# A change to a kernel

A Trainium2 kernel in raw Bass. Each change is traced through the code before it is run; then its result is given, and at the end why.

## The reference

~~~python
import numpy as np
import jax
import jax.numpy as jnp
def _softmax(x, axis=-1):
    return jax.nn.softmax(x, axis=axis)
def _gelu(x):
    return jax.nn.gelu(x, approximate=True)
def _silu(x):
    return jax.nn.silu(x)
def _sigmoid(x):
    return jax.nn.sigmoid(x)
def _layernorm(x, axis=-1, eps=1e-05):
    m = jnp.mean(x, axis=axis, keepdims=True)
    v = jnp.var(x, axis=axis, keepdims=True)
    return (x - m) / jnp.sqrt(v + eps)
def _scatter_add(tgt, idx, src, axis=0):
    return tgt.at[idx].add(src)
def _segment_sum(src, seg, n):
    return jax.ops.segment_sum(src, seg, n)
kernel_name = 'mk_gnn_resnorm_d2_gnn_r32_5a5948'
def setup_inputs(seed: int=0):
    np.random.seed(seed)
    _w = jnp.asarray
    def _rec_inputs():
        import jax
        import jax.numpy as jnp
        _gk = jax.random.key(seed)
        x = -0.0009044 + 1 * jax.random.normal(jax.random.fold_in(_gk, 1), (3125, 32), jnp.float32)
        _s = jax.random.randint(jax.random.fold_in(_gk, 2), (50000,), 0, 3125, jnp.int32)
        _d = jax.random.randint(jax.random.fold_in(_gk, 3), (50000,), 0, 3125, jnp.int32)
        _loop = jnp.arange(3125, dtype=jnp.int32)
        src = jnp.concatenate([_s, _d, _loop])
        dst = jnp.concatenate([_d, _s, _loop])
        _o = jnp.argsort(dst, stable=True)
        src = src[_o]
        dst = dst[_o]
        edge_attr_16 = 0.000254156 + 0.999948 * jax.random.normal(jax.random.fold_in(_gk, 12), (103125, 16), jnp.float32)
        return (x, src, dst, edge_attr_16)
    x, src, dst, edge_attr_16 = _rec_inputs()
    def _L0_gnn_setup():
        import jax, jax.numpy as jnp
        import numpy as np
        N_NODES = 50000
        N_EDGES = 25000
        NODE_D, EDGE_D = (32, 16)
        FLOW_IN, FLOW_H, FLOW_OUT = (2 * NODE_D + EDGE_D, 64, 64)
        NODE_H, NODE_OUT = (64, 32)
        def _mlp(h, W1, b1, W2, b2):
            h = jax.nn.relu(h @ W1 + b1)
            return h @ W2 + b2
        key = jax.random.key(seed)
        ks = jax.random.split(key, 8)
        return {'x': jax.random.normal(ks[0], (N_NODES, NODE_D), dtype=jnp.float32), 'edge_index': jax.random.randint(ks[1], (2, N_EDGES), 0, N_NODES, dtype=jnp.int64), 'edge_attr': jax.random.normal(ks[2], (N_EDGES, EDGE_D), dtype=jnp.float32), 'Wf1': jax.random.normal(ks[3], (FLOW_IN, FLOW_H), dtype=jnp.float32) * (1.0 / np.sqrt(FLOW_IN)), 'bf1': jnp.zeros((FLOW_H,), dtype=jnp.float32), 'Wf2': jax.random.normal(ks[4], (FLOW_H, FLOW_OUT), dtype=jnp.float32) * (1.0 / np.sqrt(FLOW_H)), 'bf2': jnp.zeros((FLOW_OUT,), dtype=jnp.float32), 'Wn1': jax.random.normal(ks[5], (FLOW_OUT, NODE_H), dtype=jnp.float32) * (1.0 / np.sqrt(FLOW_OUT)), 'bn1': jnp.zeros((NODE_H,), dtype=jnp.float32), 'Wn2': jax.random.normal(ks[6], (NODE_H, NODE_OUT), dtype=jnp.float32) * (1.0 / np.sqrt(NODE_H)), 'bn2': jnp.zeros((NODE_OUT,), dtype=jnp.float32)}
    _L0_gnn_all = _L0_gnn_setup()
    _L0_gnn_in = {k: v for k, v in _L0_gnn_all.items() if k in ('Wf1', 'bf1', 'Wf2', 'bf2', 'Wn1', 'bn1', 'Wn2', 'bn2')}
    del _L0_gnn_all
    def _L1_gnn_setup():
        import jax, jax.numpy as jnp
        import numpy as np
        N = 3125
        E = 50000
        F_IN = 32
        F_OUT = 32
        key = jax.random.key(seed)
        k1, k2, k3, k4, k5 = jax.random.split(key, 5)
        x = jax.random.normal(k1, (N, F_IN), dtype=jnp.float32)
        edge_src = jax.random.randint(k2, (E,), 0, N, dtype=jnp.int32)
        edge_dst = jax.random.randint(k3, (E,), 0, N, dtype=jnp.int32)
        bound = 1.0 / np.sqrt(2 * F_IN)
        W = jax.random.uniform(k4, (2 * F_IN, F_OUT), minval=-bound, maxval=bound, dtype=jnp.float32)
        b = jax.random.uniform(k5, (F_OUT,), minval=-bound, maxval=bound, dtype=jnp.float32)
        return {'x': x, 'W': W, 'b': b, 'edge_src': edge_src, 'edge_dst': edge_dst}
    _L1_gnn_all = _L1_gnn_setup()
    _L1_gnn_in = {k: v for k, v in _L1_gnn_all.items() if k in ('W', 'b')}
    del _L1_gnn_all
    return {'x': x, 'src': src, 'dst': dst, 'edge_attr_16': edge_attr_16, 'L0_gnn_Wf1': _L0_gnn_in['Wf1'], 'L0_gnn_bf1': _L0_gnn_in['bf1'], 'L0_gnn_Wf2': _L0_gnn_in['Wf2'], 'L0_gnn_bf2': _L0_gnn_in['bf2'], 'L0_gnn_Wn1': _L0_gnn_in['Wn1'], 'L0_gnn_bn1': _L0_gnn_in['bn1'], 'L0_gnn_Wn2': _L0_gnn_in['Wn2'], 'L0_gnn_bn2': _L0_gnn_in['bn2'], 'L1_gnn_W': _L1_gnn_in['W'], 'L1_gnn_b': _L1_gnn_in['b']}
def reference(x, src, dst, edge_attr_16, L0_gnn_Wf1, L0_gnn_bf1, L0_gnn_Wf2, L0_gnn_bf2, L0_gnn_Wn1, L0_gnn_bn1, L0_gnn_Wn2, L0_gnn_bn2, L1_gnn_W, L1_gnn_b):
    import jax
    import jax.numpy as jnp
    def _L0_gnn_ref(x, edge_index, edge_attr, Wf1, bf1, Wf2, bf2, Wn1, bn1, Wn2, bn2):
        import jax, jax.numpy as jnp
        import numpy as np
        N_NODES = 50000
        N_EDGES = 25000
        NODE_D, EDGE_D = (32, 16)
        FLOW_IN, FLOW_H, FLOW_OUT = (2 * NODE_D + EDGE_D, 64, 64)
        NODE_H, NODE_OUT = (64, 32)
        def _mlp(h, W1, b1, W2, b2):
            h = jax.nn.relu(h @ W1 + b1)
            return h @ W2 + b2
        past, future = (edge_index[0], edge_index[1])
        x_p = x[past]
        x_f = x[future]
        flow_fwd = jnp.concatenate([x_f, x_p, edge_attr], axis=1)
        flow_bwd = jnp.concatenate([x_p, x_f, edge_attr], axis=1)
        flow_total_in = jnp.concatenate([flow_fwd, flow_bwd], axis=0)
        flow_processed = _mlp(flow_total_in, Wf1, bf1, Wf2, bf2)
        dest = jnp.concatenate([future, past], axis=0)
        flow_total = jax.ops.segment_sum(flow_processed, dest, num_segments=x.shape[0])
        return _mlp(flow_total, Wn1, bn1, Wn2, bn2)
    def _L1_gnn_ref(x, W, b, edge_src, edge_dst):
        import jax, jax.numpy as jnp
        import numpy as np
        N = 3125
        E = 50000
        F_IN = 32
        F_OUT = 32
        n = x.shape[0]
        msgs = x[edge_src]
        summed = jax.ops.segment_sum(msgs, edge_dst, num_segments=n)
        cnt = jax.ops.segment_sum(jnp.ones_like(edge_dst, dtype=x.dtype), edge_dst, num_segments=n)
        neigh_mean = summed / jnp.maximum(cnt, 1.0)[:, None]
        h = jnp.concatenate([x, neigh_mean], axis=1)
        return jax.nn.relu(h @ W + b)
    edge_index = jnp.stack([src, dst])
    x = _layernorm(x + _L0_gnn_ref(x, edge_index, edge_attr_16, L0_gnn_Wf1, L0_gnn_bf1, L0_gnn_Wf2, L0_gnn_bf2, L0_gnn_Wn1, L0_gnn_bn1, L0_gnn_Wn2, L0_gnn_bn2), axis=-1)
    x = _layernorm(x + _L1_gnn_ref(x, L1_gnn_W, L1_gnn_b, src, dst), axis=-1)
    return x
_drawn_inputs = setup_inputs
def setup_inputs(seed=0):
    import zlib
    import numpy as np
    out = dict(_drawn_inputs(seed))
    spreads = {'L0_gnn_bf1': (0.0, 0.1),
     'L0_gnn_bf2': (0.0, 0.1),
     'L0_gnn_bn1': (0.0, 2.0),
     'L0_gnn_bn2': (0.0, 2.0)}
    factors = {}
    for name, (base, spread) in spreads.items():
        noise = np.random.default_rng([zlib.crc32(name.encode()), seed]).standard_normal(out[name].shape)
        drawn = base * np.exp(spread * noise) if base else spread * noise
        out[name] = jnp.asarray(drawn.astype(out[name].dtype))
    for name, factor in factors.items():
        out[name] = (out[name] * factor).astype(out[name].dtype)
    return out
~~~

## The kernel

This version passes the check below. Parts that the changes do not touch are left out, as marked.

~~~python
import concourse.bass as bass
from concourse import mybir
from contextlib import ExitStack
P = 128
N, F = 3125, 32
E, FE = 103125, 16
HID = 64
NB = 25
NP = NB * P
NPS = NP + P
PAD_NODE = N
TRASH = N + 1
CHUNKS = [(j, min(4, NB - j)) for j in range(0, NB, 4)]
G = 4
GS = 6
CS = G * GS
ES = CS * P
NS = -(-E // ES)
NG = NS * GS
EP = NS * ES
HW = HID + 1
SW = F + 1
# ... lines 23 to 37 stand in the diff
    u16, bf16 = mybir.dt.uint16, mybir.dt.bfloat16
    ALU, ACT, AX = mybir.AluOpType, mybir.ActivationFunctionType, mybir.AxisListType.X
    ds = bass.ds
    SRC, DST = 0, 1
    ctx = ExitStack()
    with ctx:
        def sb(name, shape, dt=fp32):
            return ctx.enter_context(nc.sbuf_tensor(name, shape, dt))
        def pb(name, shape):
            return ctx.enter_context(nc.psum_tensor(name, shape, fp32))
        def sem(name):
            return ctx.enter_context(nc.semaphore(name))
# ... lines 50 to 54 left out
        xn = sb("xn", [P, NB, F])
        xparts = sb("xparts", [P, NB, XW], bf16)
# ... lines 57 to 85 left out
        ident = sb("ident", [P, P])
# ... lines 87 to 96 left out
        xs = xs_room[0:XW, :]
# ... lines 98 to 100 left out
        flag = sb("flag", [1, 1], i32)
# ... lines 102 to 115 stand in the diff
        trash_shift = [sb(f"trash_shift{i}", [P, NS, CS]) for i in range(2)]
        base_before = sb("base_before", [P, NS + 1], i32)
        same = [sb("same_src", [P, R, G, P])[:, :, :, :], ring(R * G * 2 * HID, R, P)]
        earlier = sb("earlier", [P, G, P])
        dup = sb("dup", [P, G])
# ... lines 121 to 127 stand in the diff
        spare = [ends_bc[i][:, :, :].rearrange("p a e -> p (a e)").bitcast(fp32) for i in range(2)]
        def two(room, rows, at):
            return room[0:rows, at:at + 8 * P].rearrange("k (a n) -> k a n", a=2)
        nT, uT, fT = two(spare[0], 2 * F + 1, 0), two(spare[0], HID + 1, 8 * P), two(spare[0], HID, 16 * P)
        xT, hT = two(spare[1], F + 1, 0), two(spare[1], HW, 8 * P)
# ... lines 133 to 140 stand in the diff
        s_ends = sem("ends_in")
# ... lines 142 to 146 left out
        s_xTc = sem("xT_copied")
# ... lines 148 to 161 left out
        s_ea = [sem(f"ea_landed{r}") for r in range(R)]
# ... lines 163 to 169 stand in the diff
        s_T = sem("eaT_made")
        s_Tc = sem("eaT_copied")
# ... lines 172 to 178 left out
        s_one = sem("one_hots_made")
        s_xg = sem("features_gathered")
        s_xgc = sem("features_copied")
        s_one1 = sem("l1_one_hots_made")
        s_xg1 = sem("l1_features_gathered")
        s_xg1c = sem("l1_features_copied")
# ... lines 185 to 195 left out
        s_sqd = sem("sqrt_done")
# ... lines 197 to 203 stand in the diff
        s_sums1 = sem("l1_sums_ready")
# ... lines 205 to 210 left out
        W_DMAS = 2 * G + 2 + 1 + 1 + 2 + 2 + 2 * PARTS
# ... lines 212 to 218 stand in the diff
        @block.sync
        def _(sp):
            sp.wait_ge(s_zero, 1)
            sp.dma_start(xn[0:FULLX, :, :], x.rearrange("(p j) f -> p j f", j=NB)).then_inc(s_x, 16)
            cut0 = (NS - 1) * ES
            cut1 = cut0 + FULLE * CS
            for side, e in ((DST, dst), (SRC, src)):
# ... lines 226 to 245 left out
            def program(windows):
                if windows:
                    sp.wait_ge(s_tab, 32)
                def load_ea(n, s, g):
                    sp.wait_ge(s_T, n + 1)
                    cols = slice(g * G, (g + 1) * G)
                    if isinstance(s, int) and s == NS - 1:
                        first, rest = s * ES, min(G, RESTE - g * G)
                        sp.dma_start(ea_in[g % R][0:FULLE, :, :],
                                     ea[first:first + FULLE * CS, :].rearrange("(p c) f -> p c f", c=CS)[:, cols, :]).then_inc(s_ea[g % R], 16)
                        first += FULLE * CS + g * G
                        sp.dma_start(ea_in[g % R][FULLE:FULLE + 1, 0:rest, :],
                                     ea[first:first + rest, :].rearrange("(p c) f -> p c f", p=1)).then_inc(s_ea[g % R], 16)
# ... lines 259 to 261 left out
                def load_supertile(s):
                    if windows:
                        first = sp.value_load(base_i[0:1, ds(s, 1)], min_val=0, max_val=NP - P)
                        sp.dma_start(win_rows[:, ds(s % 2, 1), :].rearrange("p a f -> p (a f)"),
                                     row_table[DST][ds(first, P), :]).then_inc(s_win_in, 16)
                    for side in range(2):
                        sp.dma_start(ends_bc[side][:, ds(s % 2, 1), :].rearrange("p a e -> p (a e)"),
                                     bc_rows(side, s)).then_inc(s_bc[side], 16)
# ... lines 270 to 276 stand in the diff
                load_supertile(0)
# ... lines 278 to 286 left out
                again = SRC if windows else DST
                sp.wait_ge(s_n[7], NC)
                if windows:
                    sp.wait_ge(s_one, NS * NB)
                sp.dma_start(ends_bc[again][:, 0, :], bc_rows(again, 0)).then_inc(s_bc[again], 16)
                with sp.Fori(1, NS) as s:
                    if windows:
                        sp.wait_ge(s_one1, (s - 1) * NB + 1)
                    else:
                        sp.wait_ge(s_mask1, (s - 1) * GS + 1)
                    sp.dma_start(ends_bc[again][:, ds(s % 2, 1), :].rearrange("p a e -> p (a e)"), bc_rows(again, s)).then_inc(s_bc[again], 16)
                if not windows:
                    for t in range(G):
                        sp.wait_ge(s_put1[t], 16 * (1 + NG))
                        sp.dma_start(parts[:, t, :, 0:SW], nei_sum[t][0:NP, :].rearrange("(p j) f -> p j f", j=NB)).then_inc(s_parts1, 16)
# ... lines 302 to 310 left out
        def _(pool):
# ... lines 312 to 322 left out
            def program(windows):
                sides = (SRC,) if windows else (SRC, DST)
                if not windows:
                    for t in range(G):
                        pool.dma_start(nei_sum[t].rearrange("(p j) f -> p (j f)", p=P), zrow[:, 0:NPS // P * SW]).then_inc(s_put1[t], 16)
                    for t in range(G):
# ... lines 329 to 339 stand in the diff
                                .then_inc(s_got[side][o % depth][c], 16)
                def scatter(n, g):
# ... lines 342 to 346 left out
                    for j, side in enumerate(sides):
                        for c in range(G):
# ... lines 349 to 351 left out
                            pool.indirect_dma_start(
                                out=hid_sum[c], in_=sums[side][:, g % 2, c, :], in_offset=None,
                                out_offset=bass.IndirectOffsetOnAxis(ap=put_idx[side][g][:, c:c + 1], axis=0),
# ... lines 355 to 364 stand in the diff
                    if scatter:
                        scatter(s * GS + g, g)
                with pool.Fori(0, NS - 1) as s:
                    for g in range(GS):
                        step(s, g, gather, scatter)
                for g in range(GS):
                    step(NS - 1, g, gather, scatter)
# ... lines 372 to 381 stand in the diff
                            .then_inc(s_got1[o % depth][c], 16)
                def scatter1(n, g):
# ... lines 384 to 388 left out
                    for c in range(G):
                        pool.indirect_dma_start(
# ... lines 391 to 398 stand in the diff
                for g in range(GS):
                    step(NS - 1, g, gather1, None if windows else scatter1)
# ... lines 401 to 405 left out
        def _(act):
# ... lines 407 to 413 stand in the diff
                act.dma_start(Wends[0:F, (2 + k) * HID:(3 + k) * HID], Wf1[F * (1 - k):F * (2 - k), :]).then_inc(s_we, 16)
# ... lines 415 to 418 left out
            for q, (j0, nj) in enumerate(CHUNKS):
                if q + 1 < NC:
                    copy_xT(q + 1)
                if nj > 2:
                    act.wait_ge(s_rows, q + 1)
                    nc.scalar.activation(tables[:, j0 + 2:j0 + nj, :],
                                         (ps_pre[1], ps_dd[SRC][1])[q % 2][:, 0:(nj - 2) * 4 * HID]
                                         .rearrange("p (j f) -> p j f", f=4 * HID), ACT.Copy).then_inc(s_rowsa, 1)
# ... lines 427 to 429 left out
            for c in range(G):
                for k in range(2):
                    act.dma_start(Cblk[c * FE:(c + 1) * FE, c, k * HID:(k + 1) * HID], Wf1[2 * F:2 * F + FE, :]).then_inc(s_w, 16)
# ... lines 433 to 440 left out
            for side in range(2):
                for h in range(2):
                    act.wait_ge(s_endsT, 2 * side + h + 1)
                    nc.scalar.activation(ends_T[side][:, 4 * h:4 * h + 4, :],
                                         (ps_pre[0], ps_pre[1])[h][0:TC, :].rearrange("r (t p) -> r t p", t=4), ACT.Copy).then_inc(s_endsTc, 1)
            act.wait_ge(s_flag, 1)
            fast = act.value_load(flag[0:1, 0:1], min_val=0, max_val=1)
            def program(windows):
# ... lines 449 to 455 stand in the diff
                    if g in mine:
                        act.wait_ge(s_add, s * k_mine + mine.index(g) + 1)
                        before = pre_sum[:, g % 2, :]
                    else:
                        act.wait_ge(s_pre, n + 1)
                        before = ps_pre[g % 2][:, :]
                    nc.scalar.activation(
                        hid[:, g % 2, :, :].rearrange("p c (k f) -> p c k f", k=2)[:, :, :, 0:HID],
                        before.rearrange("p (c k f) -> p c k f", c=G, k=2), ACT.Relu).then_inc(s_hid, 1)
# ... lines 465 to 471 stand in the diff
                    for k, (to, scalars, others) in enumerate(jobs):
# ... lines 473 to 478 left out
                    last.then_inc(made, 1)
# ... lines 480 to 493 left out
                def copy_sums(n, g):
                    act.wait_ge(s_B, R + n + 1)
                    act.wait_ge(s_sums_free, n + 1)
                    for side in sides:
                        last = nc.scalar.activation(
                            sums[side][:, g % 2, :, :],
                            ps_dd[side][g % 2][:, 0:G * HW].rearrange("p (c f) -> p c f", c=G), ACT.Copy)
                    last.then_inc(s_sums, 1)
# ... lines 502 to 507 stand in the diff
                    more = not (isinstance(s, int) and g + 2 >= GS)
                    if windows and g == BY_PE[0] - 1:
                        copy_xs(s)
# ... lines 511 to 518 stand in the diff
                for g in range(GS):
                    step(NS - 1, g)
                for t in range(NC + 2):
                    if 1 <= t <= NC:
# ... lines 523 to 525 left out
                        nc.scalar.activation(fT[:, q % 2, 0:w], ps_dd[0][q % 2][0:HID, 0:w], ACT.Copy).then_inc(s_n[3], 1)
                    if 2 <= t:
# ... lines 528 to 530 left out
                        nc.scalar.activation(uT[0:HID, q % 2, 0:w], ps_dd[1][q % 2][0:HID, 0:w], ACT.Relu, bias=bn1s[:, 0:1]).then_inc(s_n[5], 1)
                act.wait_ge(s_sq, 1)
                nc.scalar.activation(stat[:, 2, :], stat[:, 1, :], ACT.Sqrt, bias=eps[:, 0:1], scale=1.0 / F).then_inc(s_sqd, 1)
                def masks1(n, s, g):
# ... lines 535 to 538 left out
                    else:
                        act.wait_ge(s_bc[DST], 16 * (s + 1 + NS))
                        equal([job_same(DST, s, g)], n, s_apart1, s_mask1, g % R)
                def copy_sums1(n, g):
                    act.wait_ge(s_B1, R + n + 1)
                    act.wait_ge(s_sums1_free, n + 1)
                    nc.scalar.activation(
                        sums[DST][:, g % 2, :, 0:SW],
                        ps_dd[DST][g % 2][:, 0:G * SW].rearrange("p (c f) -> p c f", c=G), ACT.Copy).then_inc(s_sums1, 1)
                def copy_xg(s):
                    act.wait_ge(s_xg1, HOT + (s + 1) * NB)
# ... lines 550 to 556 stand in the diff
                masks1(1, 0, 1)
                def step1(s, g):
                    n = s * GS + g
                    if windows and g == BY_PE[0] - 1:
# ... lines 561 to 563 left out
                    if not (isinstance(s, int) and g + 2 >= GS):
# ... lines 565 to 570 left out
                for q, (j0, nj) in enumerate(CHUNKS):
                    act.wait_ge(s_m[3], q + 1)
                    nc.scalar.activation(nT[0:2 * F, q % 2, 0:nj * P], ps_pre[q % 2][0:2 * F, 0:nj * P], ACT.Copy).then_inc(s_m[4], 1)
# ... lines 574 to 580 left out
        def _(dve):
# ... lines 582 to 606 left out
            v.tensor_scalar(ident[:, :], row_no[:, :], col_no[:, 0:1], None, ALU.is_equal).then_inc(s_const, 1)
# ... lines 608 to 632 left out
            v.tensor_scalar(flag[:, :], ps_win[0:1, 0:1], -1.0, None, ALU.is_lt).then_inc(s_flag, 1)
# ... lines 634 to 639 left out
            split(xn).then_inc(s_xp, 1)
# ... lines 641 to 648 left out
            def program(windows):
                chain[0] = before
                sides = (SRC,) if windows else (SRC, DST)
                mine, depth = plan(windows)
                k_mine = len(mine)
# ... lines 654 to 661 left out
                def rows(small):
# ... lines 663 to 681 left out
                def window_T(n, s, g):
                    if windows:
                        dve.wait_ge(s_bc[DST], 16 * (s + 1))
# ... lines 685 to 687 left out
                def add(n, s, g):
                    o = mine.index(g)
                    dve.wait_ge(s_pre, n + 1)
                    for side in sides:
                        for c in range(G):
                            dve.wait_ge(s_got[side][o % depth][c], 16 * (s * (k_mine // depth) + o // depth + 1))
# ... lines 694 to 701 left out
                def flush(s, signal, sums_of, ready, need):
                    first = dve.value_load(base_before[0:1, ds(s, 1)], min_val=0, max_val=NP - P)
                    dve.wait_ge(ready, need)
                    for whole, bank, width in sums_of:
                        last = v.tensor_tensor(whole[0:width, ds(first, P)], whole[0:width, ds(first, P)], bank[0:width, 0:P], ALU.add)
                    last.then_inc(signal, 1)
                def one_hots(s, piece, again, used, made):
# ... lines 709 to 721 stand in the diff
                        copy_idx(s, o, which, signal)
                    elif not (isinstance(s, int) and s == NS - 1):
                        copy_idx(s + 1, o - k_mine, which, signal)
                for o in range(depth):
                    copy_idx(0, o, sides, s_idx)
                window_T(0, 0, 0)
# ... lines 728 to 734 stand in the diff
                    if more:
                        window_T(n + 1, s + (g + 1) // GS, (g + 1) % GS)
                    if g in mine:
                        add(n, s, g)
                        next_idx(s, g, sides, s_idx)
                    if windows and g == 0:
                        flush(s, s_win_free, [(hid_win_sum, ps_win, HW)], s_B, R + s * GS)
# ... lines 742 to 759 left out
                for t in range(NC + 3):
                    if t < NC:
                        j0, nj = CHUNKS[t]
                        dve.wait_ge(s_n[0], t + 1)
                        v.tensor_tensor(hT[:, t % 2, 0:nj * P].rearrange("f (j p) -> f j p", j=nj),
                                        ps_pre[t % 2][0:HW, 0:nj * P].rearrange("f (j p) -> f j p", j=nj),
                                        hid_cols[:, j0:j0 + nj, :], ALU.add).then_inc(s_n[1], 1)
                    if t >= 3:
# ... lines 768 to 774 stand in the diff
                        return small.rearrange("p (j a) -> p j a", a=1).to_broadcast([P, NB, F])
# ... lines 776 to 790 left out
                def prep1(n, s, g):
# ... lines 792 to 796 left out
                    if not windows:
                        dve.wait_ge(s_mask1, n + 1)
                        dedup(DST, s, g, after).then_inc(s_prep1, 1)
                for o in range(depth):
                    copy_idx(0, o, (SRC,), s_idx1)
                prep1(0, 0, 0)
# ... lines 803 to 809 stand in the diff
                    if g + 1 < GS:
                        prep1(n + 1, s, g + 1)
                    elif not (isinstance(s, int) and s == NS - 1):
# ... lines 813 to 815 left out
                    ahead(s, g, NS, s_xg1, s_one1)
                    if g in mine:
# ... lines 818 to 825 left out
                if windows:
                    flush(NS, s_win1_free, win1_sums, s_B1, R + NG)
                    for h, (j0, nj) in enumerate(((0, 15), (15, 10))):
                        dve.wait_ge(s_m[0], h + 1)
                        v.tensor_copy(total[:, j0:j0 + nj, :],
                                      ps_pre[h][:, 0:nj * SW].rearrange("p (j f) -> p j f", j=nj)).then_inc(s_m[1], 1)
                else:
# ... lines 833 to 835 left out
                    v.tensor_tensor(total[:, :, :], parts[:, 0, :, 0:SW], parts[:, 2, :, 0:SW], ALU.add).then_inc(s_m[1], 2)
# ... lines 837 to 854 left out
        def _(pe):
            pe.wait_ge(s_const, 1)
            pe.wait_ge(s_x, 16)
# ... lines 858 to 864 stand in the diff
            for q, (j0, nj) in enumerate(CHUNKS):
                if q + 1 < NC:
                    x_T(q + 1)
                pe.wait_ge(s_xTc, q + 1)
# ... lines 869 to 871 left out
                for j in range(nj):
# ... lines 873 to 878 left out
            for side in range(2):
                pe.wait_ge(s_endsf, side + 1)
                for h in range(2):
                    if side:
                        pe.wait_ge(s_endsTc, h + 1)
                    for t in range(4):
                        first = (4 * h + t) * TC
# ... lines 886 to 888 left out
            nc.tensor.matmul(ps_win[0:1, 0:1], reach[:, 3:4], ones[:, 0:1], start=True, stop=True).then_inc(s_far, 1)
            pe.wait_ge(s_flag, 1)
            fast = pe.value_load(flag[0:1, 0:1], min_val=0, max_val=1)
            def program(windows):
# ... lines 893 to 896 left out
                def ea_T(n, s, g):
                    loads = s * (GS // R) + g // R + 1
                    if isinstance(s, int) and s == NS - 1:
                        loads += g // R + 1
                    pe.wait_ge(s_ea[g % R], 16 * loads)
                    if windows and g == 0:
# ... lines 903 to 916 stand in the diff
                        for c in range(G):
                            last = nc.tensor.matmul(ps_pre[g % 2][:, c * 2 * HID:(c + 1) * 2 * HID], in_winT[:, g % R, c, :],
                                                    win_rows[:, ds(s % 2, 1), :].rearrange("p a f -> p (a f)"),
                                                    start=False, stop=c == G - 1 and not by_pe)
                    if by_pe:
                        pe.wait_ge(s_xgc, s * len(BY_PE) + BY_PE.index(g) + 1)
                        for c in range(G):
                            e0 = (BY_PE.index(g) * G + c) * P
# ... lines 925 to 949 stand in the diff
                            pe.wait_ge(s_win_free, s + 1)
                        for c in range(G):
                            nc.tensor.matmul(ps_win[0:HW, 0:P], hid[:, g % 2, c, 0:HW], in_win[:, g % R, c, :],
                                             start=g == 0 and c == 0, stop=g == GS - 1 and c == G - 1)
                    for side in sides:
                        for c in range(G):
                            h0 = HW * (1 - side)
                            last = nc.tensor.matmul(ps_dd[side][g % 2][:, c * HW:(c + 1) * HW], same[side][:, g % R, c, :],
# ... lines 958 to 960 left out
                if windows:
                    pe.wait_ge(s_xp, 1)
                    pe.sem_inc(s_xg, HOT)
                    pe.sem_inc(s_xg1, HOT)
# ... lines 965 to 971 stand in the diff
                    if g + 1 < GS:
# ... lines 973 to 984 stand in the diff
                for s in (NS - 2, NS - 1):
# ... lines 986 to 988 left out
                for t in range(NC + 3):
                    if t < NC:
                        j0, nj = CHUNKS[t]
# ... lines 992 to 994 left out
                    if 1 <= t <= NC:
# ... lines 996 to 998 left out
                        nc.tensor.matmul(ps_dd[0][q % 2][0:HID, 0:w], Wf2b[:, :], hT[:, q % 2, 0:w], start=True, stop=True).then_inc(s_n[2], 1)
                    if 2 <= t <= NC + 1:
# ... lines 1001 to 1003 left out
                        nc.tensor.matmul(ps_dd[1][q % 2][0:HID, 0:w], Wn1s[:, :], fT[:, q % 2, 0:w], start=True, stop=True).then_inc(s_n[4], 1)
                    if t >= 3:
                        q = t - 3
                        pe.wait_ge(s_n[5], q + 1)
# ... lines 1008 to 1014 stand in the diff
# ... lines 1015 to 1017 left out
                    if g not in mine:
                        turn = BY_PE.index(g)
                        pe.wait_ge(s_xg1c, s * len(BY_PE) + turn + 1)
# ... lines 1021 to 1026 left out
                    for c in range(G):
                        pe.wait_ge(s_got1[o % depth][c], 16 * (s * (len(mine) // depth) + o // depth + 1))
                    for c in range(G):
                        if windows:
                            last = nc.tensor.matmul(ps_win[0:SW, 0:P], got1[:, o % depth, c, :], in_win[:, g % R, c, :],
                                                    start=o == 0 and c == 0, stop=g == mine[-1] and c == G - 1)
                        else:
                            last = nc.tensor.matmul(ps_dd[DST][g % 2][:, c * SW:(c + 1) * SW], same[DST][:, g % R, c, :],
                                                    got1[:, o % depth, c, :], start=True, stop=True)
                    last.then_inc(s_B1, 1)
                if windows:
# ... lines 1038 to 1049 stand in the diff
                for g in range(GS):
                    step1(NS - 1, g)
                if windows:
# ... lines 1053 to 1055 left out
                    for h, (j0, nj) in enumerate(((0, 15), (15, 10))):
# ... lines 1057 to 1062 left out
                def cat_T(q):
                    j0, nj = CHUNKS[q]
# ... lines 1065 to 1083 left out
_OUTS = [((N, F), 'float32')]
def kernel(**inputs):
# ... lines 1086 to 1100 left out
    got = tuple(r.results[0][f"out_{i}_dram"] for i in range(len(_OUTS)))
    return got[0]
~~~

## The check

Each version is built for the chip and then run in the instruction-level simulator with its race detector on. The run must end, and the outputs must be finite and agree with the reference within bounds. A version can fail by a data race, a semaphore race, a deadlock, NaN or inf, wrong values, a read of memory that it has not written, or a refusal by the build. The simulator fills memory that was never written with NaN and refuses most reads of bytes that still belong to an earlier tile.

## Change 1, to the kernel above

~~~diff
--- before.py
+++ after.py
@@ -23,15 +23,17 @@
 R = 3
 PARTS = 3
 XW = PARTS * F
-BY_PE = (4, 5)
+BY_PE = (3, 4, 5)
 WIDE = len(BY_PE) * G * P
-HOT = 12
-PIECES = {GS - 1: range(0, 7), 0: range(7, 13), 1: range(13, 19), 2: range(19, NB)}
+HOT = 8
+PIECES = {3: range(0, 5), 4: range(5, 10), 5: range(10, 15), 0: range(15, 20), 1: range(20, NB)}
+EARLY = (3, 4, 5)
 TC = 102
 EPS = 1e-5
 FULLX = N // NB
 ELAST = E - (NS - 1) * ES
 FULLE, RESTE = ELAST // CS, ELAST % CS
+assert NB % HOT == 1
 assert TRASH + P <= NPS and FULLX * NB == N and NS * CS % TC == 0
 def build(nc, x, src, dst, ea, Wf1, bf1, Wf2, bf2, Wn1, bn1, Wn2, bn2, W, b, out):
     fp32, i32, u32 = mybir.dt.float32, mybir.dt.int32, mybir.dt.uint32
@@ -102,14 +104,14 @@
         ends_bc = [sb(f"ends_bc{i}", [P, 2, ES], u16) for i in range(2)]
         ea_in = [sb(f"ea_in{r}", [P, G, FE]) for r in range(R)]
         win_rows = sb("win_rows", [P, 2, 2 * HID])
-        get_idx = [[sb(f"get_idx{i}_{r}", [P, G], u32) for r in range(4)] for i in range(2)]
+        get_idx = [[sb(f"get_idx{i}_{r}", [P, G], u32) for r in range(R)] for i in range(2)]
         put_idx = [[sb(f"put_idx{i}_{r}", [P, G], u32) for r in range(GS)] for i in range(2)]
         one_of = sb("one_of", [P, HOT, WIDE], bf16)
         no_hots = one_of[:, :, :].rearrange("p j e -> p (j e)").bitcast(fp32)
         def ring(at, depth, width):
             return no_hots[:, at:at + depth * G * width].rearrange("p (r c f) -> p r c f", r=depth, c=G)
-        got = [sb("got_src", [P, 4, G, 2 * HID])[:, :, :, :], ring(0, R, 2 * HID)]
-        got1 = sb("nei_rows", [P, 4, G, SW])
+        got = [sb("got_src", [P, R, G, 2 * HID])[:, :, :, :], ring(0, R, 2 * HID)]
+        got1 = sb("nei_rows", [P, R, G, SW])
         xg = sb("xg", [P, WIDE // P, XW + 1], bf16)
         in_win_b = sb("in_win_b", [P, len(BY_PE), G, P], bf16)
         apart = [sb(f"apart{i}", [P, G, P]) for i in range(4)]
@@ -121,7 +123,7 @@
         shift = sb("shift", [P, G])
         in_win = sb("in_win", [P, R, G, P])
         in_winT = sb("in_winT", [P, R, G, P])
-        eaT = sb("eaT", [G * FE, 2, P])
+        eaT = sb("eaT", [G * FE, R, P])
         pre_sum = sb("pre_sum", [P, 2, G * 2 * HID])
         hid = sb("hid", [P, 2, G, 2 * HW])
         sums = [sb("sums_src", [P, 2, G, HW])[:, :, :, :], ring(R * G * (2 * HID + P), 2, HW)]
@@ -133,8 +135,10 @@
         cat = zrow[:, 0:NB * 2 * F].rearrange("p (j f) -> p j f", j=NB)
         ps_pre = [pb(f"ps_pre{i}", [P, 512]) for i in range(2)]
         ps_dd = [[pb(f"ps_dd{i}_{j}", [P, 512]) for j in range(2)] for i in range(2)]
-        ps_eaT = pb("ps_eaT", [P, 512])
+        ps_more = pb("ps_more", [P, 512])
         ps_win = pb("ps_win", [P, 512])
+        ps_src = ps_dd[DST] + [ps_more]
+        EA_T = 512 - P
         s_w = sem("weights_in")
         s_we = sem("first_weights_in")
         s_x = sem("x_in")
@@ -163,7 +167,7 @@
         s_win_in = sem("win_rows_landed")
         s_bc = [sem(f"ends_bc_landed{i}") for i in range(2)]
         s_idx = sem("get_idx_ready")
-        s_got = [[[sem(f"got{i}_{r}_{c}") for c in range(G)] for r in range(4)] for i in range(2)]
+        s_got = [[[sem(f"got{i}_{r}_{c}") for c in range(G)] for r in range(R)] for i in range(2)]
         s_link = sem("prep_chain")
         s_winT = sem("window_T_ready")
         s_prep = sem("prep_ready")
@@ -197,7 +201,7 @@
         s_x1 = sem("x1_ready")
         s_x1t = sem("x1_table_written")
         s_idx1 = sem("l1_get_idx_ready")
-        s_got1 = [[sem(f"l1_got_{r}_{c}") for c in range(G)] for r in range(4)]
+        s_got1 = [[sem(f"l1_got_{r}_{c}") for c in range(G)] for r in range(R)]
         s_link1 = sem("l1_prep_chain")
         s_prep1 = sem("l1_prep_ready")
         s_B1 = sem("l1_rows_used")
@@ -212,7 +216,7 @@
         NC = len(CHUNKS)
         def plan(windows):
             mine = [g for g in range(GS) if not (windows and g in BY_PE)]
-            return mine, (4 if windows else 3)
+            return mine, R
         def bc_rows(side, s):
             return ends_list[side][ds(s * ES, ES)].rearrange("(a n) -> a n", a=1).to_broadcast([P, ES])
         block = ctx.enter_context(nc.Block())
@@ -270,7 +274,7 @@
                 def supertile(s, first=False):
                     for g in range(GS):
                         load_ea(s * GS + g, s, g)
-                        if g == 1 and not (isinstance(s, int) and s == NS - 1):
+                        if g == 3 and not (isinstance(s, int) and s == NS - 1):
                             sp.wait_ge(s_pre, s * GS + 1)
                             sp.wait_ge(s_prep, s * GS + 1)
                             load_supertile(s + 1)
@@ -329,11 +333,11 @@
                         pool.wait_ge(s_put1[t], 16)
                 mine, depth = plan(windows)
                 k_mine = len(mine)
-                def gather(m, o):
+                def gather(m, o, columns=range(G)):
                     pool.wait_ge(s_idx, m + 1)
                     pool.nop(nofuse=True)
                     for side in sides:
-                        for c in range(G):
+                        for c in columns:
                             pool.indirect_dma_start(
                                 out=got[side][:, o % depth, c, :], out_offset=None, in_=row_table[side],
                                 in_offset=bass.IndirectOffsetOnAxis(ap=get_idx[side][o % depth][:, c:c + 1], axis=0))\
@@ -355,10 +359,21 @@
                                 compute_op=ALU.add).then_inc(s_put[c], 16)
                 pool.sem_inc(s_sums_free, 1)
                 lead = depth - 1
-                for o in range(lead):
-                    gather(o, o)
+                halves = (range(0, G // 2), range(G // 2, G))
+                def first(gather):
+                    for o in range(lead):
+                        gather(o, o)
+                    if windows:
+                        gather(lead, lead, halves[0])
+                first(gather)
                 def step(s, g, gather, scatter):
-                    if g in mine:
+                    if windows:
+                        if g == 0:
+                            gather(s * k_mine + lead, lead, halves[1])
+                        elif not (isinstance(s, int) and s == NS - 1):
+                            o = (g - 1) // 2
+                            gather((s + 1) * k_mine + o, o, halves[(g - 1) % 2])
+                    elif g in mine:
                         o = mine.index(g)
                         if not (isinstance(s, int) and o + lead >= k_mine):
                             gather(s * k_mine + o + lead, (o + lead) % k_mine)
@@ -372,10 +387,10 @@
                 pool.wait_ge(s_x1t, 16)
                 if not windows:
                     pool.sem_inc(s_sums1_free, 1)
-                def gather1(m, o):
+                def gather1(m, o, columns=range(G)):
                     pool.wait_ge(s_idx1, m + 1)
                     pool.nop(nofuse=True)
-                    for c in range(G):
+                    for c in columns:
                         pool.indirect_dma_start(
                             out=got1[:, o % depth, c, 0:F], out_offset=None, in_=x1_table,
                             in_offset=bass.IndirectOffsetOnAxis(ap=get_idx[SRC][o % depth][:, c:c + 1], axis=0))\
@@ -391,8 +406,7 @@
                             out=nei_sum[c], in_=sums[DST][:, g % 2, c, 0:SW], in_offset=None,
                             out_offset=bass.IndirectOffsetOnAxis(ap=put_idx[DST][g][:, c:c + 1], axis=0),
                             compute_op=ALU.add).then_inc(s_put1[c], 16)
-                for o in range(lead):
-                    gather1(o, o)
+                first(gather1)
                 with pool.Fori(0, NS - 1) as s:
                     for g in range(GS):
                         step(s, g, gather1, None if windows else scatter1)
@@ -407,7 +421,7 @@
             def copy_xT(q):
                 act.wait_ge(s_xT, q + 1)
                 w = CHUNKS[q][1] * P
-                nc.scalar.activation(xT[0:F, q % 2, 0:w], (ps_eaT, ps_win)[q % 2][0:F, 0:w], ACT.Copy).then_inc(s_xTc, 1)
+                nc.scalar.activation(xT[0:F, q % 2, 0:w], (ps_more, ps_win)[q % 2][0:F, 0:w], ACT.Copy).then_inc(s_xTc, 1)
             both = Wf1[0:2 * F, :].rearrange("(k r) f -> r k f", k=2)
             act.dma_start(Wends[0:F, 0:2 * HID].rearrange("r (k f) -> r k f", k=2), both).then_inc(s_we, 16)
             for k in range(2):
@@ -449,7 +463,7 @@
                 sides = (SRC,) if windows else (SRC, DST)
                 def copy_eaT(n, g):
                     act.wait_ge(s_T, R + n + 1)
-                    nc.scalar.activation(eaT[:, g % 2, :], ps_eaT[0:G * FE, 0:P], ACT.Copy).then_inc(s_Tc, 1)
+                    nc.scalar.activation(eaT[:, g % R, :], ps_dd[SRC][(g + 1) % 2][0:G * FE, EA_T:512], ACT.Copy).then_inc(s_Tc, 1)
                 mine, depth = plan(windows)
                 k_mine = len(mine)
                 def relu(n, s, g):
@@ -465,7 +479,7 @@
                 def copy_xs(s):
                     act.wait_ge(s_xg, HOT + (s + 1) * NB)
                     for k in range(len(BY_PE)):
-                        nc.scalar.activation(xs[:, k * G * P:(k + 1) * G * P], ps_dd[DST][k][0:XW, :], ACT.Copy).then_inc(s_xgc, 1)
+                        nc.scalar.activation(xs[:, k * G * P:(k + 1) * G * P], ps_src[k][0:XW, :], ACT.Copy).then_inc(s_xgc, 1)
                 def col(side, s, g, c):
                     return ends_f[side][:, :].rearrange("p (s c) -> p s c", s=NS)[:, ds(s, 1), g * G + c:g * G + c + 1].rearrange("p a c -> p (a c)")
                 def equal(jobs, n, distance, made, room=0):
@@ -502,6 +516,7 @@
                 masks(0, 0, 0)
                 copy_eaT(0, 0)
                 copy_eaT(1, 1)
+                copy_eaT(2, 2)
                 masks(1, 0, 1)
                 def step(s, g):
                     n = s * GS + g
@@ -511,8 +526,9 @@
                     relu(n, s, g)
                     if more:
                         masks(n + 2, s + (g + 2) // GS, (g + 2) % GS)
-                        copy_eaT(n + 2, (g + 2) % GS)
                     copy_sums(n, g)
+                    if not (isinstance(s, int) and g + R >= GS):
+                        copy_eaT(n + R, g)
                 with act.Fori(0, NS - 1) as s:
                     for g in range(GS):
                         step(s, g)
@@ -550,7 +566,7 @@
                     act.wait_ge(s_B1, R + s * GS + 1)
                     for k in range(len(BY_PE)):
                         nc.scalar.activation(xg[:, k * G:(k + 1) * G, 0:XW],
-                                             ps_dd[DST][k][:, 0:G * XW].rearrange("p (c f) -> p c f", c=G), ACT.Copy).then_inc(s_xg1c, 1)
+                                             ps_src[k][:, 0:G * XW].rearrange("p (c f) -> p c f", c=G), ACT.Copy).then_inc(s_xg1c, 1)
                 if not windows:
                     act.sem_inc(s_sums1, 2)
                 masks1(0, 0, 0)
@@ -709,13 +725,13 @@
                     if piece[0] == 0:
                         dve.wait_ge(s_bc[SRC], 16 * (s + 1 + again))
                     for j in piece:
-                        dve.wait_ge(used, s * NB + j + 1)
+                        dve.wait_ge(used, s * NB + (HOT if j == 0 else j + 1))
                         v.tensor_scalar(one_of[:, j % HOT, :],
                                         ends_bc[SRC][:, ds(s % 2, 1), BY_PE[0] * G * P:BY_PE[0] * G * P + WIDE].rearrange("p a e -> p (a e)"),
                                         node_no[:, j:j + 1], None, ALU.is_equal).then_inc(made, 1)
                 def ahead(s, g, again, used, made):
-                    if windows and g in PIECES and not (isinstance(s, int) and g == GS - 1):
-                        one_hots(s + 1 if g == GS - 1 else s, PIECES[g], again, used, made)
+                    if windows and g in PIECES and not (isinstance(s, int) and g in EARLY):
+                        one_hots(s + 1 if g in EARLY else s, PIECES[g], again, used, made)
                 def next_idx(s, g, which, signal):
                     o = mine.index(g) + depth
                     if o < k_mine:
@@ -728,7 +744,8 @@
                 prep(0, 0, 0)
                 if windows:
                     v.memset(ps_win[:, :], 0.0).then_inc(s_winz, 1)
-                    one_hots(0, PIECES[GS - 1], 0, s_xg, s_one)
+                    for g in EARLY:
+                        one_hots(0, PIECES[g], 0, s_xg, s_one)
                 def step(s, g):
                     n = s * GS + g
                     more = not (isinstance(s, int) and n == NG - 1)
@@ -768,7 +785,7 @@
                         j0, nj = CHUNKS[t - 3]
                         dve.wait_ge(s_n[6], t - 2)
                         v.tensor_tensor(y[:, j0:j0 + nj, :], xn[:, j0:j0 + nj, :],
-                                        (ps_eaT, ps_win)[(t - 3) % 2][:, 0:nj * F].rearrange("p (j f) -> p j f", j=nj),
+                                        (ps_more, ps_win)[(t - 3) % 2][:, 0:nj * F].rearrange("p (j f) -> p j f", j=nj),
                                         ALU.add).then_inc(s_n[7], 1)
                 def layer_norm(dest, source, turn):
                     def across(small):
@@ -803,7 +820,8 @@
                 if windows:
                     v.memset(ps_win[:, :], 0.0)
                     v.memset(ps_dd[SRC][1][:, :], 0.0).then_inc(s_winz, 1)
-                    one_hots(0, PIECES[GS - 1], NS, s_xg1, s_one1)
+                    for g in EARLY:
+                        one_hots(0, PIECES[g], NS, s_xg1, s_one1)
                     dve.wait_ge(s_winz, 2)
                 def step1(s, g):
                     n = s * GS + g
@@ -858,7 +876,7 @@
             def x_T(q):
                 j0, nj = CHUNKS[q]
                 for j in range(nj):
-                    last = nc.tensor.transpose((ps_eaT, ps_win)[q % 2][0:F, j * P:(j + 1) * P], xn[:, j0 + j, :], ident[:, :])
+                    last = nc.tensor.transpose((ps_more, ps_win)[q % 2][0:F, j * P:(j + 1) * P], xn[:, j0 + j, :], ident[:, :])
                 last.then_inc(s_xT, 1)
             x_T(0)
             pe.wait_ge(s_we, 16 * 5)
@@ -903,14 +921,14 @@
                         pe.wait_ge(s_win_in, 16 * (s + 1))
                     pe.nop(nofuse=True)
                     nc.tensor.transpose(
-                        ps_eaT[0:G * FE, 0:P],
+                        ps_dd[SRC][(g + 1) % 2][0:G * FE, EA_T:512],
                         ea_in[g % R][:, :, :].rearrange("p c f -> p (c f)"), ident[:, :]).then_inc(s_T, 1)
                 mine, depth = plan(windows)
                 def pre(n, s, g):
                     pe.wait_ge(s_Tc, n + 1)
                     if windows:
                         pe.wait_ge(s_winT, n + 1)
-                    last = nc.tensor.matmul(ps_pre[g % 2][:, :], eaT[:, g % 2, :],
+                    last = nc.tensor.matmul(ps_pre[g % 2][:, :], eaT[:, g % R, :],
                                             Cblk[:, :, :].rearrange("k c f -> k (c f)"), start=True, stop=not windows)
                     by_pe = g not in mine
                     if windows:
@@ -925,25 +943,31 @@
                             last = nc.tensor.matmul(ps_pre[g % 2][:, c * 2 * HID:(c + 1) * 2 * HID], xs[:, e0:e0 + P],
                                                     Wsrc[:, :], start=False, stop=c == G - 1)
                     last.then_inc(s_pre, 1)
-                def ahead(s, g, made, used, product):
-                    if windows and g in PIECES and not (isinstance(s, int) and s == NS - 1 and g == GS - 1):
+                def ahead(s, g, made, used, copied, product):
+                    if windows and g in PIECES and not (isinstance(s, int) and s == NS - 1 and g in EARLY):
+                        if PIECES[g][0] == 0 and not (isinstance(s, int) and s < 0):
+                            pe.wait_ge(copied, (s + 1) * len(BY_PE))
                         for j in PIECES[g]:
-                            pe.wait_ge(made, (s + 1 if g == GS - 1 else s) * NB + j + 1)
+                            pe.wait_ge(made, (s + 1 if g in EARLY else s) * NB + j + 1)
                             product(j).then_inc(used, 1)
                 def columns(j):
                     for k in range(len(BY_PE)):
-                        last = nc.tensor.matmul(ps_dd[DST][k][0:XW, :], xparts[:, j, :], one_of[:, j % HOT, k * G * P:(k + 1) * G * P],
+                        last = nc.tensor.matmul(ps_src[k][0:XW, :], xparts[:, j, :], one_of[:, j % HOT, k * G * P:(k + 1) * G * P],
                                                 start=j == 0, stop=j == NB - 1)
                     return last
                 def rows(j):
                     for k in range(len(BY_PE)):
                         for c in range(G):
                             e0 = (k * G + c) * P
-                            last = nc.tensor.matmul(ps_dd[DST][k][:, c * XW:(c + 1) * XW], one_of[:, j % HOT, e0:e0 + P], xparts[:, j, :],
+                            last = nc.tensor.matmul(ps_src[k][:, c * XW:(c + 1) * XW], one_of[:, j % HOT, e0:e0 + P], xparts[:, j, :],
                                                     start=j == 0 and c == 0, stop=j == NB - 1 and c == G - 1)
                     return last
                 def use(n, s, g):
                     pe.wait_ge(s_hid, n + 1)
+                    if g + R < GS:
+                        ea_T(n + R, s, g + R)
+                    elif not (isinstance(s, int) and s == NS - 1):
+                        ea_T(n + R, s + 1, g + R - GS)
                     pe.wait_ge(s_mask, n + 1)
                     if windows:
                         if g == 0:
@@ -965,7 +989,10 @@
                 ea_T(0, 0, 0)
                 pre(0, 0, 0)
                 ea_T(1, 0, 1)
-                ahead(-1, GS - 1, s_one, s_xg, columns)
+                pe.wait_ge(s_Tc, 1)
+                ea_T(2, 0, 2)
+                for g in EARLY:
+                    ahead(-1, g, s_one, s_xg, s_xgc, columns)
                 def step(s, g):
                     n = s * GS + g
                     end = isinstance(s, int) and s == NS - 1
@@ -973,12 +1000,8 @@
                         pre(n + 1, s, g + 1)
                     elif not end:
                         pre(n + 1, s + 1, 0)
-                    if g + 2 < GS:
-                        ea_T(n + 2, s, g + 2)
-                    elif not end:
-                        ea_T(n + 2, s + 1, g + 2 - GS)
                     use(n, s, g)
-                    ahead(s, g, s_one, s_xg, columns)
+                    ahead(s, g, s_one, s_xg, s_xgc, columns)
                 with pe.Fori(0, NS - 2) as s:
                     for g in range(GS):
                         step(s, g)
@@ -1008,7 +1031,7 @@
                         if q >= 2:
                             pe.wait_ge(s_n[7], q - 1)
                         for j in range(CHUNKS[q][1]):
-                            last = nc.tensor.matmul((ps_eaT, ps_win)[q % 2][:, j * F:(j + 1) * F], uT[:, q % 2, j * P:(j + 1) * P],
+                            last = nc.tensor.matmul((ps_more, ps_win)[q % 2][:, j * F:(j + 1) * F], uT[:, q % 2, j * P:(j + 1) * P],
                                                     Wn2b[:, :], start=True, stop=True)
                         last.then_inc(s_n[6], 1)
                 def use1(n, s, g):
@@ -1038,12 +1061,13 @@
                     pe.wait_ge(s_xp, 2)
                 pe.wait_ge(s_n[7], NC)
                 if windows:
-                    ahead(-1, GS - 1, s_one1, s_xg1, rows)
+                    for g in EARLY:
+                        ahead(-1, g, s_one1, s_xg1, s_xg1c, rows)
                 def step1(s, g):
                     if not windows:
                         pe.wait_ge(s_sums1, s * GS + g + 1)
                     use1(s * GS + g, s, g)
-                    ahead(s, g, s_one1, s_xg1, rows)
+                    ahead(s, g, s_one1, s_xg1, s_xg1c, rows)
                 with pe.Fori(0, NS - 1) as s:
                     for g in range(GS):
                         step1(s, g)
~~~

### Trace

1. Hunks in order.
- Constants: `BY_PE=(3,4,5)`, `WIDE`=1536, `HOT`=8, new `PIECES`, `EARLY`.
- `get_idx`, `got`, `got1`, `s_got`, `s_got1`: depth 4 to R=3; `plan` returns depth 3.
- `eaT` gets 3 slots. `ps_eaT` becomes `ps_more`, the third bank of `ps_src`; the ea transpose goes to `ps_dd[SRC][(g+1)%2][0:64, 384:512]`.
- SP: `load_supertile(s+1)` moves from g==1 to g==3.
- Pool: gathers in halves.
- ACT: `copy_eaT(2,2)` added; `copy_eaT(n+R,g)` placed after `copy_sums`; `copy_xs`, `copy_xg` read `ps_src`.
- DVE: new wait for j==0; EARLY prologue.
- PE: `ea_T` moves into `use`, R ahead; `ahead` waits on `copied`; prologue adds `s_Tc>=1`, `ea_T(2)`.

2. Space. `one_of` stays 8×1536×2 = 24576 B. `xg` grows by 776 B, `in_win_b` by 1024 B, `eaT` by 512 B; `got` shrinks by 2048 B. `xs_room` is left out. PSUM stays at 8 banks. `copy_sums` uses columns 0:260, disjoint from 384:512, but the bank is now shared.

3. Who writes the new transpose target, under which index? Let n=6s+g. `ea_T(n)` writes bank `(g+1)%2`. The prologue copies 0, 1, 2 read banks 1, 0, 1, matching `ea_T(0..2)`. In the loop `use(n)` calls `ea_T(n+3, s, g+3)`, which writes bank `(g+4)%2 = g%2`. ACT calls `copy_eaT(n + R, g)` with the unshifted `g`, so it reads bank `(g+1)%2`. The slot `eaT[:, g%3]` is right, since (g+3)%3 = g%3. The bank is wrong: for n=0, `ea_T(3)` writes `ps_dd[SRC][0]`, and `copy_eaT(3,0)` reads `ps_dd[SRC][1][0:64,384:512]`. At wrap, g=3: `ea_T(6, s+1, 0)` writes bank 1, `copy_eaT(6,3)` reads bank 0. The mismatch holds on every loop trip. The old call passed `(g+2)%GS`, the shifted index.

4. What does `copy_eaT(3,0)` meet in bank 1? It waits `s_T >= R+n+1` = 7, three seed counts (the seed line is left out; `sp.wait_ge(s_T, n+1)` before the first load requires it) plus four transposes. Those bytes hold the output of `ea_T(2)`, so they are written and finite. Slot 0 of `eaT` receives group 2's edge attributes in place of group 3's. Every later group gets a neighbour's attributes, which makes the values wrong on every schedule.

5. Is that read ordered against the next PE write to bank 1? The ACT order in step(0) is `relu(0)`, `masks(2)`, `copy_sums(0)`, `copy_eaT(3)`; step(1) begins with `relu(1)`. On PE, `use(1)` waits `s_hid >= 2`, the increment of `relu(1)`, then `ea_T(4, s, 4)` writes bank `(4+1)%2` = 1, columns 384:512, partitions 0:64: the same bytes `copy_eaT(3,0)` reads. `relu(1)` follows `copy_eaT(3)` in the ACT queue. The Trainium skill, "PSUM — Partial Sum Buffer", states that the ScalarE queue is strict FIFO, but does not say that a later instruction's increment covers an earlier instruction's completed read. The intended arrangement leans on the same chain two steps back (`ea_T(n+3)` against `copy_eaT(n+1)`), where `pre(n+1)` also waits `s_Tc >= n+2`. With the wrong bank, `ea_T(4)` is preceded only by `pre(2)` with `s_Tc >= 3`, which covers copies 0..2, not copy 3. The explicit completion wait is missing for this pair; only queue order through `s_hid` stands.

6. The other direction: is the data read by the copy ordered after its writer? `copy_eaT(n+3,g)` reads what `ea_T(n+2)` wrote; `s_T` covers it. The `use(n+1)` sums matmuls into that bank follow `s_hid >= n+2`, as in step 5. The earlier `use(n-1)` matmuls precede `ea_T(n+3)` on PE, and matmuls complete in order per the Trainium skill, "TensorE: Matmul & The Clock Gate". No concurrent write from that side. Against `copy_sums(n-2)` on bank `g%2`, `ea_T(n+3)` is behind `relu(n)`, two ACT steps later, and `s_Tc >= n+2` names `copy_eaT(n+1)`, issued after `copy_sums(n-2)`.

7. Prologue. `ea_T(2)` writes bank 1 after `s_Tc >= 1`, closing against copy 0. `ea_T(3)` overwrites bank 0 after `pre(1)` waited `s_Tc >= 2`. `use(0)` writes bank 0 only. Bank 1: `ea_T(4)` follows `pre(2)`, `s_Tc >= 3`. `eaT` slot 0 is rewritten by copy 3 after `relu(0)` waited on `pre(0)` through `s_pre` or `s_add`. Closed.

8. `s_ea` counts. `ea_T(n+3)` needs load n+3, which waits `s_T >= n+4`, that is `ea_T(n)` done. At g==3 SP waits `s_pre >= 6s+1`, `s_prep >= 6s+1`, both met before PE reaches `use(s,3)`. `ea_T(s+1,0)`, in `use(s,3)`, waits `s_win_in >= 16(s+2)`, issued after load (s,3) and before load (s+1,0). No cycle. The last copy guard `g+R >= GS` matches PE's guard in the last supertile.

9. One-hot ring. Slots j%8; j=24 and the next j=0 share slot 0. `s_xg` is seeded with 8. For j≥1, `used >= 25s+j+1` means product 25s+j−8 is done, the previous user for j≥8; for j in 1..7 the previous user is the earlier supertile's j+16, also covered. For j=0 of supertile s, `used >= 25s+8` means all 25s products are done, including j=24. Prologue: DVE makes j=0..7 freely, j=8 needs product 0, which PE issues after `ea_T(2)` without further DVE input. No cycle. DVE at (s,3) waits `s_bc[SRC] >= 16(s+2)`, issued at SP g==3. The one-hots of s−1 read `ends_bc` slot (s+1)%2 until DVE step (s−1,1); the body of `prep` is left out.

10. `ps_src` reuse. `copy_xs(s)` runs at ACT g==2, waiting for 8+25(s+1), reached at PE step (s,1). PE's `start` matmul for s+1 at g==3 waits `s_xgc >= 3(s+1)`. `pre(s,3)` waits `s_xgc >= 3s+1`. `xs` overwrite at (s+1,2) follows `relu` of (s,5). Closed. `ps_more`'s earlier reader `copy_xT` is on ACT before `copy_eaT(0)`, which PE waited for.

11. Pool halves. `first` gathers o=0,1 whole and o=2 columns 0,1; g=0 adds o=2 columns 2,3. g=1,2 gather (s+1,0), needing `s_idx >= 3(s+1)+1`, raised after `add(s,0)`; g=3,4 give o=1; g=5 gives o=2's first half after `add(s,2)`. Each `s_got[..][c]` gains 16 per supertile, matching `16(s+1)`. The scatter waits are left out; both halves finish before the next index copy, since `add` waits on all four columns. No fault shown.

12. Weighing. The bank mismatch of step 3 is certain on every schedule and gives finite wrong edge terms from group 3 onward. The pair of step 5 is a possible race, met earlier, but `ea_T(4)` still waits on the completion increment of a later ACT instruction in a strict FIFO queue, so it probably counts as ordered. The certain fault ranks first: wrong values are forecast, with a reported race on `ps_dd[SRC][1]` second.

Verdict before the run: it gives wrong values (chance of passing: 3 in 100).

### Result

The version gave wrong values.

~~~text
output 0 (3125, 32): relative error 7.155e-02 (under 2e-2 is asked for); farthest at (3070, 7): 0.9452067613601685 for 0.3733694851398468
~~~

## Trying a fix

Step 3 of the trace found this fault. The relative error 7.155e-02 with finite output fits it: `copy_eaT(n + R, g)` passes unshifted `g`, so with odd `R` it reads the other `ps_dd[SRC]` bank than `ea_T` wrote. The repair passes the wrapped shifted index.

~~~diff
--- before.py
+++ after.py
@@ -529,5 +529,5 @@
                     copy_sums(n, g)
                     if not (isinstance(s, int) and g + R >= GS):
-                        copy_eaT(n + R, g)
+                        copy_eaT(n + R, (g + R) % GS)
                 with act.Fori(0, NS - 1) as s:
                     for g in range(GS):
~~~

`(g + R) % GS` gives the bank that `ea_T` writes, at the wrap too, and leaves slot `g % R` unchanged. `ea_T(n+3)` then overwrites only bytes read by `copy_eaT(n+1)`, which `pre(n+1)` awaited through `s_Tc`. No count or space changes. The remaining risk is a fault elsewhere that the wrong values hid, in the half gathers, the one-hot pieces or left-out lines. Chance of passing: 88 in 100.

The patched version passed the check.

The patched version passed, so the run confirms the wrapped index; it was not run on a chip. The patch cures the fault: it adds no wait and gives up neither an overlap nor any part of the change. The printed lines show no second call to mend, since the three prologue copies already match. No run tested the half gathers and the one-hot pieces: they stand under `if windows`, and `flag` is never 1 here, since it asks whether a sum of 0/1 compares is below -1.0.

## Why change 1 failed

The code gives the rule: the copy has to read the bank that `ea_T` wrote for the same group, so the two calls need indices of the same parity for the bank; for the slot of `eaT` the copy's index has to equal that of `pre` modulo 3. Before the change `copy_eaT(n + 2, (g + 2) % GS)` passed it, and the transpose had one fixed bank, `ps_eaT`, so parity chose only the slot of `eaT`. A chip would read the same wrong bank (not run).

The trace in hindsight. Step 3 decided it, and step 4 fixed the outcome as finite values. The ring count of step 9 holds: for j in 1..7 slot j was last used by the earlier supertile's j+16, and the wait covers product 25s+j−8, which is that supertile's j+17, so j+16 is done as well. On the doubt of step 5, the simulator reported wrong values and no race on `ps_dd[SRC][1]`. In the patched version copy 3 reads bank 0, whose transpose columns are next written by `ea_T(5)` behind `s_Tc >= 4`, so that pair is gone. Step 4's seed of `s_T` and parts of steps 2, 9 and 11 rest on left-out lines.

To carry over. When a producer's lookahead changes (here 2 to 3 groups) and a buffer is chosen by the group index modulo a number, check that the consumer's index equals the producer's for each modulus it feeds: `g % 3` hid the slip here, `(g + 1) % 2` did not.
